# Extra dummy matmuls spread through the tensor engine's program, over embedding, attention, routing and the hand-over to the experts, to fill its idle gaps

A Trainium2 kernel in raw Bass, reviewed for correctness before it was run.

## The reference

~~~python
import numpy as np
import jax
import jax.numpy as jnp
def _softmax(x, axis=-1):
    return jax.nn.softmax(x, axis=axis)
def _gelu(x):
    return jax.nn.gelu(x, approximate=True)
def _silu(x):
    return jax.nn.silu(x)
def _sigmoid(x):
    return jax.nn.sigmoid(x)
def _layernorm(x, axis=-1, eps=1e-05):
    m = jnp.mean(x, axis=axis, keepdims=True)
    v = jnp.var(x, axis=axis, keepdims=True)
    return (x - m) / jnp.sqrt(v + eps)
def _scatter_add(tgt, idx, src, axis=0):
    return tgt.at[idx].add(src)
def _segment_sum(src, seg, n):
    return jax.ops.segment_sum(src, seg, n)
kernel_name = 'mk_vit_tower_cls_d1_tok_img768_r4_720362'
def setup_inputs(seed: int=0):
    np.random.seed(seed)
    _w = jnp.asarray
    def _rec_inputs():
        import jax
        import jax.numpy as jnp
        _rk = jax.random.key(seed)
        x = -0.00016672 + 0.999947 * jax.random.normal(jax.random.fold_in(_rk, 1), (16, 3, 96, 96), jnp.float32)
        cls_tok = 0.02 * jax.random.normal(jax.random.fold_in(_rk, 5), (1, 1, 192), jnp.float32)
        return (x, cls_tok)
    x, cls_tok = _rec_inputs()
    def _L0_tok_setup():
        import jax, jax.numpy as jnp
        import numpy as np
        IMAGE_SIZE = 96
        PATCH = 16
        EMBED = 192
        NUM_PATCHES = (IMAGE_SIZE // PATCH) ** 2
        PATCH_DIM = PATCH * PATCH * 3
        def _patchify(x, patch):
            b, c, h, w = x.shape
            nh, nw = (h // patch, w // patch)
            x = x.reshape(b, c, nh, patch, nw, patch)
            x = x.transpose(0, 2, 4, 1, 3, 5)
            return x.reshape(b, nh * nw, c * patch * patch)
        key = jax.random.key(seed)
        k1, k2, k3, k4, k5 = jax.random.split(key, 5)
        x = jax.random.normal(k1, (64, 3, IMAGE_SIZE, IMAGE_SIZE), dtype=jnp.float32)
        W_emb = jax.random.normal(k2, (PATCH_DIM, EMBED), dtype=jnp.float32) * 0.02
        b_emb = jnp.zeros((EMBED,), dtype=jnp.float32)
        pos_embedding = jax.random.normal(k3, (1, NUM_PATCHES + 1, EMBED), dtype=jnp.float32) * 0.02
        cls_token = jax.random.normal(k4, (1, 1, EMBED), dtype=jnp.float32) * 0.02
        return {'x': x, 'W_emb': W_emb, 'b_emb': b_emb, 'pos_embedding': pos_embedding, 'cls_token': cls_token}
    _L0_tok_all = _L0_tok_setup()
    _L0_tok_in = {k: v for k, v in _L0_tok_all.items() if k in ('W_emb', 'b_emb', 'pos_embedding', 'cls_token')}
    del _L0_tok_all
    def _L0_attn_setup():
        import jax, jax.numpy as jnp
        import numpy as np
        N_HEADS = 12
        WINDOW = 12
        STRIDE = 3
        N_ANCHORS = 12
        EPS = 1e-06
        def fmap(x):
            return jax.nn.elu(x) + 1.0
        def _local_band(q, k, v, window):
            B, H, S, D = q.shape
            w = min(window, S)
            half = w // 2
            k_pad = jnp.pad(k, ((0, 0), (0, 0), (half, half), (0, 0)))
            v_pad = jnp.pad(v, ((0, 0), (0, 0), (half, half), (0, 0)))
            q_f = fmap(q)
            k_f = fmap(k_pad)
            idx = jnp.arange(S)[:, None] + jnp.arange(w)[None, :]
            k_unf = k_f[:, :, idx, :]
            v_unf = v_pad[:, :, idx, :]
            qk = jnp.einsum('bhsd,bhswd->bhsw', q_f, k_unf)
            out = jnp.einsum('bhsw,bhswd->bhsd', qk, v_unf)
            norm = jnp.clip(qk.sum(-1, keepdims=True), 1e-06, None)
            return out / norm
        def _stride_band(q, k, v, stride):
            k_s = fmap(k[:, :, ::stride])
            v_s = v[:, :, ::stride]
            q_f = fmap(q)
            kv = jnp.einsum('bhsd,bhse->bhde', k_s, v_s)
            out = jnp.einsum('bhsd,bhde->bhse', q_f, kv)
            k_sum = k_s.sum(axis=2)
            norm = jnp.clip(jnp.einsum('bhsd,bhd->bhs', q_f, k_sum)[..., None], 1e-06, None)
            return out / norm
        def _global_band(q, k, v, anchor_q, n_heads, n_anchors):
            B, H, S, D = q.shape
            aq = anchor_q.reshape(1, n_heads, n_anchors, D)
            aq = jnp.broadcast_to(aq, (B, n_heads, n_anchors, D))
            aq_f = fmap(aq)
            k_f = fmap(k)
            kv = jnp.einsum('bhsd,bhse->bhde', k_f, v)
            anchor_out = jnp.einsum('bhad,bhde->bhae', aq_f, kv)
            k_sum = k_f.sum(axis=2)
            anchor_norm = jnp.clip(jnp.einsum('bhad,bhd->bha', aq_f, k_sum)[..., None], 1e-06, None)
            anchor_out = anchor_out / anchor_norm
            q_f = fmap(q)
            anchor_k = fmap(aq)
            qk = jnp.einsum('bhsd,bhad->bhsa', q_f, anchor_k)
            out = jnp.einsum('bhsa,bhae->bhse', qk, anchor_out)
            qk_sum = jnp.clip(qk.sum(-1, keepdims=True), 1e-06, None)
            return out / qk_sum
        key = jax.random.key(seed)
        ks = jax.random.split(key, 4)
        B, S, D = (4, 512, 192)
        x = jax.random.normal(ks[0], (B, S, D), dtype=jnp.float32)
        qkv_w = jax.random.normal(ks[1], (3 * D, D), dtype=jnp.float32) * 0.02
        out_w = jax.random.normal(ks[2], (D, D), dtype=jnp.float32) * 0.02
        anchor_q = jax.random.normal(ks[3], (1, N_ANCHORS, D), dtype=jnp.float32) * 0.02
        w_local = jnp.float32(1.0 / 2.0)
        w_stride = jnp.float32(1.0 / 3.0)
        w_global = jnp.float32(1.0 / 6.0)
        return {'x': x, 'qkv_w': qkv_w, 'out_w': out_w, 'anchor_q': anchor_q, 'w_local': w_local, 'w_stride': w_stride, 'w_global': w_global}
    _L0_attn_all = _L0_attn_setup()
    _L0_attn_in = {k: v for k, v in _L0_attn_all.items() if k in ('qkv_w', 'out_w', 'anchor_q', 'w_local', 'w_stride', 'w_global')}
    del _L0_attn_all
    def _L0_ffn_setup():
        import jax, jax.numpy as jnp
        import numpy as np
        B, T, DM, DF, E, K = (4, 256, 192, 768, 8, 2)
        key = jax.random.key(seed)
        k0, k1, k2, k3 = jax.random.split(key, 4)
        x = jax.random.normal(k0, (B, T, DM), jnp.float32)
        Wg = jax.random.normal(k1, (DM, E), jnp.float32) * 0.02
        W1 = jax.random.normal(k2, (E, DM, DF), jnp.float32) * 0.02
        b1 = jnp.zeros((E, DF), jnp.float32)
        W2 = jax.random.normal(k3, (E, DF, DM), jnp.float32) * 0.02
        b2 = jnp.zeros((E, DM), jnp.float32)
        return {'x': x, 'Wg': Wg, 'W1': W1, 'b1': b1, 'W2': W2, 'b2': b2}
    _L0_ffn_all = _L0_ffn_setup()
    _L0_ffn_in = {k: v for k, v in _L0_ffn_all.items() if k in ('Wg', 'W1', 'b1', 'W2', 'b2')}
    del _L0_ffn_all
    return {'x': x, 'cls_tok': cls_tok, 'L0_tok_W_emb': _L0_tok_in['W_emb'], 'L0_tok_b_emb': _L0_tok_in['b_emb'], 'L0_tok_pos_embedding': _L0_tok_in['pos_embedding'], 'L0_tok_cls_token': _L0_tok_in['cls_token'], 'L0_attn_qkv_w': _L0_attn_in['qkv_w'], 'L0_attn_out_w': _L0_attn_in['out_w'], 'L0_attn_anchor_q': _L0_attn_in['anchor_q'], 'L0_attn_w_local': _L0_attn_in['w_local'], 'L0_attn_w_stride': _L0_attn_in['w_stride'], 'L0_attn_w_global': _L0_attn_in['w_global'], 'L0_ffn_Wg': _L0_ffn_in['Wg'], 'L0_ffn_W1': _L0_ffn_in['W1'], 'L0_ffn_b1': _L0_ffn_in['b1'], 'L0_ffn_W2': _L0_ffn_in['W2'], 'L0_ffn_b2': _L0_ffn_in['b2']}
def reference(x, cls_tok, L0_tok_W_emb, L0_tok_b_emb, L0_tok_pos_embedding, L0_tok_cls_token, L0_attn_qkv_w, L0_attn_out_w, L0_attn_anchor_q, L0_attn_w_local, L0_attn_w_stride, L0_attn_w_global, L0_ffn_Wg, L0_ffn_W1, L0_ffn_b1, L0_ffn_W2, L0_ffn_b2):
    import jax
    import jax.numpy as jnp
    def _L0_tok_ref(x, W_emb, b_emb, pos_embedding, cls_token):
        import jax, jax.numpy as jnp
        import numpy as np
        IMAGE_SIZE = 96
        PATCH = 16
        EMBED = 192
        NUM_PATCHES = (IMAGE_SIZE // PATCH) ** 2
        PATCH_DIM = PATCH * PATCH * 3
        def _patchify(x, patch):
            b, c, h, w = x.shape
            nh, nw = (h // patch, w // patch)
            x = x.reshape(b, c, nh, patch, nw, patch)
            x = x.transpose(0, 2, 4, 1, 3, 5)
            return x.reshape(b, nh * nw, c * patch * patch)
        b = x.shape[0]
        patches = _patchify(x, PATCH)
        tok = jnp.einsum('bnd,de->bne', patches, W_emb) + b_emb
        cls = jnp.broadcast_to(cls_token, (b, 1, EMBED))
        tok = jnp.concatenate([cls, tok], axis=1)
        return tok + pos_embedding[:, :tok.shape[1], :]
    def _L0_attn_ref(x, qkv_w, out_w, anchor_q, w_local, w_stride, w_global):
        import jax, jax.numpy as jnp
        import numpy as np
        N_HEADS = 12
        WINDOW = 12
        STRIDE = 3
        N_ANCHORS = 12
        EPS = 1e-06
        def fmap(x):
            return jax.nn.elu(x) + 1.0
        def _local_band(q, k, v, window):
            B, H, S, D = q.shape
            w = min(window, S)
            half = w // 2
            k_pad = jnp.pad(k, ((0, 0), (0, 0), (half, half), (0, 0)))
            v_pad = jnp.pad(v, ((0, 0), (0, 0), (half, half), (0, 0)))
            q_f = fmap(q)
            k_f = fmap(k_pad)
            idx = jnp.arange(S)[:, None] + jnp.arange(w)[None, :]
            k_unf = k_f[:, :, idx, :]
            v_unf = v_pad[:, :, idx, :]
            qk = jnp.einsum('bhsd,bhswd->bhsw', q_f, k_unf)
            out = jnp.einsum('bhsw,bhswd->bhsd', qk, v_unf)
            norm = jnp.clip(qk.sum(-1, keepdims=True), 1e-06, None)
            return out / norm
        def _stride_band(q, k, v, stride):
            k_s = fmap(k[:, :, ::stride])
            v_s = v[:, :, ::stride]
            q_f = fmap(q)
            kv = jnp.einsum('bhsd,bhse->bhde', k_s, v_s)
            out = jnp.einsum('bhsd,bhde->bhse', q_f, kv)
            k_sum = k_s.sum(axis=2)
            norm = jnp.clip(jnp.einsum('bhsd,bhd->bhs', q_f, k_sum)[..., None], 1e-06, None)
            return out / norm
        def _global_band(q, k, v, anchor_q, n_heads, n_anchors):
            B, H, S, D = q.shape
            aq = anchor_q.reshape(1, n_heads, n_anchors, D)
            aq = jnp.broadcast_to(aq, (B, n_heads, n_anchors, D))
            aq_f = fmap(aq)
            k_f = fmap(k)
            kv = jnp.einsum('bhsd,bhse->bhde', k_f, v)
            anchor_out = jnp.einsum('bhad,bhde->bhae', aq_f, kv)
            k_sum = k_f.sum(axis=2)
            anchor_norm = jnp.clip(jnp.einsum('bhad,bhd->bha', aq_f, k_sum)[..., None], 1e-06, None)
            anchor_out = anchor_out / anchor_norm
            q_f = fmap(q)
            anchor_k = fmap(aq)
            qk = jnp.einsum('bhsd,bhad->bhsa', q_f, anchor_k)
            out = jnp.einsum('bhsa,bhae->bhse', qk, anchor_out)
            qk_sum = jnp.clip(qk.sum(-1, keepdims=True), 1e-06, None)
            return out / qk_sum
        B, S, D = x.shape
        H = N_HEADS
        hd = D // H
        qkv = (x @ qkv_w.T).reshape(B, S, 3, H, hd)
        qkv = jnp.transpose(qkv, (2, 0, 3, 1, 4))
        q, k, v = (qkv[0], qkv[1], qkv[2])
        wn = jax.nn.softmax(jnp.stack([w_local, w_stride, w_global]))
        wl, ws, wg = (wn[0], wn[1], wn[2])
        out_local = _local_band(q, k, v, WINDOW)
        out_stride = _stride_band(q, k, v, STRIDE)
        out_global = _global_band(q, k, v, anchor_q, H, N_ANCHORS)
        out = wl * out_local + ws * out_stride + wg * out_global
        out = jnp.transpose(out, (0, 2, 1, 3)).reshape(B, S, D)
        return out @ out_w.T
    def _L0_ffn_ref(x, Wg, W1, b1, W2, b2):
        import jax, jax.numpy as jnp
        import numpy as np
        B, T, DM, DF, E, K = (4, 256, 192, 768, 8, 2)
        m = x.shape[-1]
        xs = x.reshape(-1, m)
        S = xs.shape[0]
        n_exp = W1.shape[0]
        logits = xs @ Wg
        probs = jax.nn.softmax(logits, axis=-1)
        topv, topi = jax.lax.top_k(probs, K)
        cw = topv / jnp.sum(topv, axis=-1, keepdims=True)
        combine_weights = cw.T
        eid_flat = topi.T.reshape(-1)
        dispatch_mask = jnp.argsort(eid_flat)
        e_sorted = eid_flat[dispatch_mask]
        dispatched = xs[dispatch_mask % S]
        expert_outputs = jnp.zeros_like(dispatched)
        for e in range(n_exp):
            sel = (e_sorted == e)[:, None].astype(dispatched.dtype)
            h = jax.nn.relu(dispatched @ W1[e] + b1[e])
            expert_outputs = expert_outputs + sel * (h @ W2[e] + b2[e])
        rerouted = jnp.zeros((S * K, m), expert_outputs.dtype).at[dispatch_mask].set(expert_outputs)
        rerouted = rerouted.reshape(K, S, m)
        combined = jnp.einsum('ks,ksm->sm', combine_weights, rerouted)
        return combined.reshape(x.shape).astype(x.dtype)
    h = _L0_tok_ref(x, L0_tok_W_emb, L0_tok_b_emb, L0_tok_pos_embedding, L0_tok_cls_token)
    h = jnp.concatenate([jnp.broadcast_to(cls_tok, (h.shape[0], 1, h.shape[2])), h], axis=1)
    h = h + _L0_attn_ref(_layernorm(h, axis=-1), L0_attn_qkv_w, L0_attn_out_w, L0_attn_anchor_q, L0_attn_w_local, L0_attn_w_stride, L0_attn_w_global)
    h = h + _L0_ffn_ref(_layernorm(h, axis=-1), L0_ffn_Wg, L0_ffn_W1, L0_ffn_b1, L0_ffn_W2, L0_ffn_b2)
    return h
_drawn_inputs = setup_inputs
def setup_inputs(seed=0):
    import zlib
    import numpy as np
    out = dict(_drawn_inputs(seed))
    spreads = {'L0_tok_b_emb': (0.0, 0.1), 'L0_ffn_b1': (0.0, 0.1), 'L0_ffn_b2': (0.0, 0.1)}
    factors = {}
    for name, (base, spread) in spreads.items():
        noise = np.random.default_rng([zlib.crc32(name.encode()), seed]).standard_normal(out[name].shape)
        drawn = base * np.exp(spread * noise) if base else spread * noise
        out[name] = jnp.asarray(drawn.astype(out[name].dtype))
    for name, factor in factors.items():
        out[name] = (out[name] * factor).astype(out[name].dtype)
    return out
~~~

## The kernel before

This version passed the check below.

Parts that the change does not touch are left out, as marked.

~~~python
from contextlib import ExitStack
import numpy as np
import concourse.bass as bass
from concourse import mybir
F32 = mybir.dt.float32
F32R = mybir.dt.float32r
I32 = mybir.dt.int32
U32 = mybir.dt.uint32
ALU = mybir.AluOpType
ACT = mybir.ActivationFunctionType
AX = mybir.AxisListType
IMAGES = 16
CH, SIDE, PATCH = 3, 96, 16
GRID = SIDE // PATCH
D = 192
SEQ = GRID * GRID + 2
TOK = IMAGES * SEQ
PER = 3
GTOK = PER * SEQ
GROUPS = -(-IMAGES // PER)
HALF = D // 2
HEADS, HD = 12, 16
HH = HEADS // 2
ANCH = 12
HA = HH * ANCH
WIN, STRIDE = 12, 3
KS = 4
KCH = CH * PATCH * PATCH // 128
E, DF = 8, 768
FCH = DF // 128
TOP = 2
SLOTS = 128
REGION = -(-TOK // SLOTS)
EXTRA = (TOP * TOK - 1) // SLOTS
TILES = E + EXTRA
EMPTY = E * REGION
ROW = D + 2
PASS = DF // 2
AHEAD = 4
WARM = 10
HEAD = 128
TAIL = D - HEAD
BIAS_LO = 96
END = BIAS_LO + 1
NS = 6
EPS_LN = 1e-5
EPS_DEN = 1e-6
ROWS = IMAGES * GRID
def group(g):
    n = min(PER, IMAGES - PER * g)
    return g * GTOK, n * SEQ, n
CONSTS = {
    "ident": (128, 128),
    "band": (GTOK + 1, GTOK),
    "blk": (HALF, HALF),
    "ablk": (HA, HALF),
    "vmask": (GTOK, 2 * PER),
    "strided": (GTOK, GTOK),
    "tri": (GTOK, E * E),
    "before": (GTOK, GTOK),
    "region": (GTOK, E),
    "number": (128, GROUPS + 1),
    "repeat": (SEQ, GTOK),
    "expert": (1, E),
    "full": (1, E * (REGION - 1)),
    "tile": (1, EXTRA * E),
}
OFF = {}
_at = 0
for _n, (_p, _c) in CONSTS.items():
    OFF[_n] = _at
    _at += _c
CONST_COLS = _at
def constants():
    c = np.zeros((128, CONST_COLS), np.float32)
    def put(name, a):
        p, n = CONSTS[name]
        c[:p, OFF[name]:OFF[name] + n] = a.reshape(p, n)
    put("ident", np.eye(128))
    j, s = np.arange(GTOK)[:, None], np.arange(GTOK)[None, :]
    same = j // SEQ == s // SEQ
    band = same & (j >= s - WIN // 2) & (j < s + WIN - WIN // 2)
    pos = np.arange(GTOK) % SEQ
    padded = np.maximum(0, WIN // 2 - pos) + np.maximum(0, pos + (WIN - WIN // 2) - SEQ)
    put("band", np.concatenate([band, padded[None]], 0))
    h = np.arange(HALF) // HD
    put("blk", h[:, None] == h[None, :])
    put("ablk", (np.arange(HA) // ANCH)[:, None] == h[None, :])
    img = (np.arange(GTOK) // SEQ)[:, None] == np.arange(PER)[None, :]
    strided = img & ((np.arange(GTOK) % SEQ % STRIDE) == 0)[:, None]
    put("vmask", np.stack([strided, img], 1))
    put("strided", same & ((np.arange(GTOK) % SEQ % STRIDE) == 0)[:, None])
    e = np.arange(E)
    put("tri", np.broadcast_to((e[:, None] > e[None, :])[None], (GTOK, E, E)))
    put("before", j < s)
    put("region", np.broadcast_to(e * REGION * SLOTS, (GTOK, E)))
    put("number", np.concatenate([np.arange(128)[:, None] + np.arange(GROUPS) * GTOK,
                                  np.arange(128)[:, None] + TOK], 1))
    put("repeat", np.arange(SEQ)[:, None] == (np.arange(GTOK) % SEQ)[None, :])
    put("expert", e)
    put("full", np.broadcast_to(np.arange(1, REGION) * SLOTS, (E, REGION - 1)))
    put("tile", np.broadcast_to(np.arange(EXTRA)[:, None], (EXTRA, E)))
    return c
def build(nc, x, cls_tok, w_emb, b_emb, pos_emb, cls0, qkv_w, out_w, anchor_q, w_loc, w_str, w_glo,
          wg, w1, b1, w2, b2, consts, out):
    sent = nc.dram_tensor("sent", (EMPTY + 1, SLOTS, ROW), F32).ap()
    sums = nc.dram_tensor("sums", (TOK + SLOTS, D), F32).ap()
    halves = nc.dram_tensor("halves", (2, E, DF), F32).ap()
    with ExitStack() as ctx:
        def pool(stack):
            def sb(name, shape, dt=F32):
                return stack.enter_context(nc.sbuf_tensor(name, shape, dt))
            return sb
        def sem(name):
            return ctx.enter_context(nc.semaphore(name))
        ps = [ctx.enter_context(nc.psum_tensor(f"ps{i}", [128, 512], F32)) for i in range(8)]
# ... lines 117 to 122 left out
        epsv = sb("epsv", [GTOK, 1])
        ones = sb("ones", [GTOK, 128])
        lead = sb("lead", [1, 1])
        row = sb("row", [GTOK, GROUPS, TOP, ROW])
# ... lines 127 to 163 left out
        XW = PER * (GTOK + SEQ)
# ... lines 165 to 322 left out
        ac_v = sem("ac_v")
        ac_keys_turned = sem("ac_keys_turned")
        ac_local_queries = sem("ac_local_queries")
        ac_strided_queries = sem("ac_strided_queries")
# ... lines 327 to 363 left out
        def xhat_bank(g):
            return ps[7] if g >= 4 else ps[g % 2]
        def by_image(bank, n, imgs):
            return bank.rearrange("p (i t) -> p i t", i=2)[:, :, 0:n].rearrange("p i (b s) -> p i b s", s=SEQ)
        w1lo = w1s[:].bitcast(F32R)
        def patches_over(engine):
# ... lines 370 to 388 left out
            sp.dma_start(posa[1:SEQ, :], pos_emb[0]).then_inc(pos_in, 16)
            sp.dma_start(posb[1:2, :], cls0.rearrange("a b d -> (a b) d")).then_inc(pos_in, 16)
            sp.dma_start(posb[2:SEQ, :], b_emb.partition_broadcast(SEQ - 2)).then_inc(pos_in, 16)
            sp.dma_start(qkvw[:], qkv_w.rearrange("(r p) c -> p r c", p=HALF)).then_inc(qkvw_in, 16)
            sp.dma_start(outw[:], out_w.rearrange("(r p) c -> p r c", p=HALF)).then_inc(outw_in, 16)
            sp.dma_start(wgs[:], wg.rearrange("(i p) e -> p i e", p=HALF)).then_inc(wg_in, 16)
            sp.dma_start(b2s[:], b2).then_inc(wg_in, 16)
            sp.wait_ge(x_in[CH - 1], 16 * GRID)
            sp.wait_ge(wemb_in, 16)
            sp.dma_start(b1s[:], b1).then_inc(b1_in, 16)
            sp.dma_start(w1s[TAIL:END, :, 1, :], b1.partition_broadcast(END - TAIL)).then_inc(b1_in, 16)
            for e in range(0, E, 2):
                sp.dma_start(w1s[:, e:e + 2, 0], w1[e:e + 2, 0:HEAD].rearrange("e p f -> p e f")).then_inc(w1_in, 16)
                sp.dma_start(w1s[0:TAIL, e:e + 2, 1], w1[e:e + 2, HEAD:D].rearrange("e p f -> p e f")).then_inc(w1_in, 16)
            sp.wait_ge(gp_blank, 1)
            sp.dma_start(sent.rearrange("r p c -> p r c"),
                         blank[:].unsqueeze(1).broadcast_to([SLOTS, EMPTY + 1, ROW])).then_inc(sent_blank, 16)
            sp.dma_start(sums[TOK:], blank[:, 0:D]).then_inc(sums_in, 16)
            def load_w2(e):
                sp.dma_start(w2s[:, e], w2[e].rearrange("(k p) c -> p k c", p=128)).then_inc(w2_in, 16)
            for e in range(AHEAD):
                load_w2(e)
            sp.wait_ge(gp_bias_split, 2)
            sp.wait_ge(b1_in, 32)
            sp.dma_start(halves[0], b1hi[:].bitcast(F32)).then_inc(bias_out, 16)
            sp.dma_start(halves[1], b1lo[:].bitcast(F32)).then_inc(bias_out, 16)
            sp.wait_ge(bias_out, 32)
            sp.dma_start(w1s[TAIL:TAIL + 1, :, 1, :], halves[0:1]).then_inc(bias_in, 16)
            sp.dma_start(w1s[BIAS_LO:END, :, 1, :], halves[1:2]).then_inc(bias_in, 16)
            attention_over(sp)
            for e in range(AHEAD, E):
                load_w2(e)
            def repeat_high(e):
                sp.wait_ge(ac_w1_high, e + 1)
                sp.dma_start(w1hi[TAIL:128, e, 1, :].bitcast(F32), w1hi[0:TAIL, e, 1, :].bitcast(F32)).then_inc(dup_in, 16)
            for e in range(E - 2):
                repeat_high(e)
            sp.wait_ge(sent_in, 16 * TOP * GROUPS)
            def load_tile(j):
                if j < E:
                    source = sent[j * REGION]
                else:
                    place_of = sp.value_load(tab[0:1, 1, j - E:j - E + 1], min_val=0, max_val=EMPTY)
                    source = sent[bass.ds(place_of, 1)].rearrange("r p c -> (r p) c")
                sp.dma_start(xs[:, j % NS, 0:D], source[:, 0:D]).then_inc(xs_in[j % NS], 16)
                sp.dma_start(xs[:, j % NS, D:], source[:, HEAD:]).then_inc(xs_in[j % NS], 16)
            for j in range(NS):
                load_tile(j)
            for g in range(GROUPS):
                t0, n, _ = group(g)
                sp.wait_ge(dv_first, g + 1)
                sp.dma_start(sums[t0:t0 + n, :], first[0:n, g, :]).then_inc(sums_in, 16)
            for e in range(E - 2, E):
                repeat_high(e)
            sp.wait_ge(dv_tab, 1)
            for j in range(NS, TILES):
                sp.wait_ge(pe_tile_turned, j - NS + 1)
                sp.wait_ge(added, 16 * (j - NS + 1))
                load_tile(j)
            sp.wait_ge(added, 16 * TILES)
            flat = out.rearrange("b s d -> (b s) d")
            sp.dma_start(flat.rearrange("(q r) c -> q (r c)", q=IMAGES),
                         sums[0:TOK].rearrange("(q r) c -> q (r c)", q=IMAGES)).then_inc(out_done, 16)
            sp.wait_ge(out_done, 16)
        @block.tensor
        def _(pe):
            pe.wait_ge(dv_one, 1)
            for n in range(WARM):
                pe.matmul(ps[4][:, 0:128], ones[:], ones[:], start=True, stop=True)
            pe.wait_ge(ident_in, 16)
            def turn_patches(k):
                for wh in range(2):
                    u = 2 * k + wh
                    if wh:
                        pe.wait_ge(ac_patch_rows, k // 2 + 1)
                    else:
                        pe.wait_ge(dv_patch_rows, k // 2 + 1)
                    if u >= 4:
                        pe.wait_ge(ac_patches if wh else dv_patches, k - 1)
                    for w in range(3):
                        last = pe.transpose(ps[u % 4][:, w * ROWS:(w + 1) * ROWS],
                                            xr[:, 3 * wh + w, 8 * k:8 * k + 8, :].rearrange("p y x -> p (y x)"),
                                            ident[0:ROWS, 0:ROWS])
                    last.then_inc(pe_patch_turned, 1)
            def embed_part(g, k):
                t0, n, _ = group(g)
                ins = pe.matmul(ps[6 + g % 2][0:n, 0:D], xT[:, k, t0:t0 + n], wemb[:, k, :],
                                start=(k == 0), stop=(k == KCH - 1))
                if k == KCH - 1:
                    ins.then_inc(pe_embedded, 1)
            def first_parts(k):
                if k == 0:
                    pe.wait_ge(wemb_in, 16)
                    pe.wait_ge(dv_class_zero, 1)
                pe.wait_ge(dv_patches, k + 1)
                pe.wait_ge(ac_patches, k + 1)
                for g in range(2):
                    embed_part(g, k)
            for k in range(KCH):
                turn_patches(k)
                if k >= 2:
                    first_parts(k - 2)
            first_parts(KCH - 2)
            first_parts(KCH - 1)
            pe.wait_ge(consts_in, 16)
            pe.wait_ge(pos_in, 64)
            for k, part in enumerate((posa, posb)):
                last = pe.matmul(ps[5][0:GTOK, 0:D], const("repeat"), part[:], start=(k == 0), stop=(k == 1))
            last.then_inc(pe_base, 1)
            def turn_projections():
                pe.wait_ge(qkvw_in, 16)
                pe.wait_ge(ac_base, 1)
                for i in range(2):
                    for r3 in range(2):
                        for r in range(3):
                            last = pe.transpose(ps[2 + 2 * i + r3][0:HALF, r * HALF:(r + 1) * HALF],
                                                qkvw[:, 3 * r3 + r, i * HALF:(i + 1) * HALF], ident[0:HALF, 0:HALF])
                        last.then_inc(pe_weights_turned, 1)
            def turn_anchors():
                pe.wait_ge(outw_in, 16)
                pe.wait_ge(ac_weights, 3)
                for i in range(2):
                    for r in range(2):
                        last = pe.transpose(ps[4][0:HALF, (2 * i + r) * HALF:(2 * i + r + 1) * HALF],
                                            outw[:, r, i * HALF:(i + 1) * HALF], ident[0:HALF, 0:HALF])
                last.then_inc(pe_weights_turned, 1)
                pe.wait_ge(gp_anchors, 2)
                pe.wait_ge(ac_weights, 4)
                for i in range(2):
                    anchors = aqT[:, i].rearrange("p h d -> p (h d)")
                    pe.transpose(ps[5][0:HALF, i * HA:(i + 1) * HA], anchors, ident[0:HA, 0:HA])
                    last = pe.matmul(ps[5][0:GTOK, 160 + i * HALF:160 + (i + 1) * HALF], ones[0:HA, 0:GTOK], anchors,
                                     start=True, stop=True)
                last.then_inc(pe_weights_turned, 1)
            def embed(g):
                pe.wait_ge(dv_embedded, g - 1)
                for k in range(KCH):
                    embed_part(g, k)
            def xhat_turn(g):
                t0, n, _ = group(g)
                pe.wait_ge(dv_xhat, g + 1)
                if g >= 4:
                    pe.wait_ge(dv_embedded, GROUPS)
                    pe.wait_ge(ac_xhat_turned, g)
                elif g >= 2:
                    pe.wait_ge(ac_xhat_turned, g - 1)
                for i in range(2):
                    last = pe.transpose(xhat_bank(g)[0:HALF, i * GTOK:i * GTOK + n],
                                        xn[0:n, g, i * HALF:(i + 1) * HALF], ident[0:n, 0:n])
                last.then_inc(pe_xhat_turned, 1)
            turn_projections()
            xhat_turn(0)
            def project_qkv(g):
                t0, n, _ = group(g)
                if g == 0:
                    pe.wait_ge(ac_weights, 4)
                pe.wait_ge(ac_xhat_turned, g + 1)
                if g >= 2:
                    pe.wait_ge(ac_strided_queries, g - 1)
                elif g == 1:
                    pe.wait_ge(dv_features, 1)
                if g >= 1:
                    pe.wait_ge(ac_keys_turned, g)
                for i in range(2):
                    last = pe.matmul(ps[2][0:n, 0:2 * D], xhT[:, i, t0:t0 + n], wT[:, i, 0:2 * D],
                                     start=(i == 0), stop=(i == 1))
                last.then_inc(pe_qk, 1)
                for i in range(2):
                    last = pe.matmul(ps[3][0:n, 0:D], xhT[:, i, t0:t0 + n], wT[:, i, 2 * D:3 * D],
                                     start=(i == 0), stop=(i == 1))
                last.then_inc(pe_v, 1)
            def project_out(g):
                t0, n, _ = group(g)
                pe.wait_ge(ac_heads, g + 1)
                pe.wait_ge(ac_from_anchors, min(g + 2, GROUPS))
                for i in range(2):
                    last = pe.matmul(ps[0][0:n, 0:D], oT[:, g % 2, i, 0:n], woT[:, i, :], start=(i == 0), stop=(i == 1))
                last.then_inc(pe_projected, 1)
            def outputs(g, i):
                t0, n, imgs = group(g)
                w = max(n, HALF)
                pe.wait_ge(dv_keys_values, 4 * g + 4)
                pe.wait_ge(dv_windows, 4 * g + 4)
                pe.wait_ge(gp_head_values, HH * (g + 1))
                pe.wait_ge(ac_from_anchors, g + 1)
                if g >= 1:
                    pe.wait_ge(ac_heads, g)
                else:
                    pe.wait_ge(ac_xhat_turned, GROUPS)
                o = ps[7][0:HALF, i * GTOK:i * GTOK + w]
                for hh in range(HH):
                    pe.matmul(o, vexp[0:n, g % 2, i * HH + hh, :], at[0:n, g % 2, i * HH + hh, 0:w],
                              start=(hh == 0), stop=False, skip_group_check=True)
                for kind in range(2):
                    for b in range(imgs):
                        last = pe.matmul(o, kvb[:, g % 2, i, kind * PER + b, :],
                                         qx[:, g % 2, kind, i, b * GTOK:b * GTOK + w],
                                         start=False, stop=(kind == 1 and b == imgs - 1), skip_group_check=True)
                if i == 1:
                    last.then_inc(pe_heads, 1)
            def key_sums(g):
                t0, n, _ = group(g)
                pe.wait_ge(dv_features, g + 1)
                if g >= 1:
                    pe.wait_ge(dv_key_sums, g)
                else:
                    pe.wait_ge(ac_weights, 6)
                pe.matmul(ps[4][0:n, 0:D], band[:, 0:n], ktok[:, g % KS, :], start=True, stop=True)
                pe.matmul(ps[4][0:n, D:2 * D], strided[0:n, 0:n], ktok[0:n, g % KS, :], start=True, stop=True).then_inc(pe_key_sums, 1)
            def turn_keys(g):
                t0, n, _ = group(g)
                pe.wait_ge(ac_v, g + 1)
                for i in range(2):
                    last = pe.transpose(ps[3][0:HALF, i * GTOK:i * GTOK + n], ktok[0:n, g % KS, i * HALF:(i + 1) * HALF],
                                        ident[0:n, 0:n])
                last.then_inc(pe_keys_turned, 1)
            def turn_queries(g):
                t0, n, imgs = group(g)
                pe.wait_ge(dv_queries, g + 1)
# ... lines 608 to 622 left out
            def through_anchors(g):
# ... lines 624 to 632 left out
                for i in range(2):
                    pe.matmul(ps[0][0:HA, i * GTOK:i * GTOK + n], aq[:, i, :], qgT[:, g % 2, i, 0:n],
                              start=True, stop=True)
                for i in range(2):
                    last = pe.matmul(ps[0][0:HA, 256 + i * PER:256 + i * PER + imgs], aq[:, i, :], ksum[:, g, i, 0:imgs],
                                     start=True, stop=True)
                last.then_inc(pe_on_anchors, 1)
            def keys_values(g, m):
# ... lines 641 to 645 left out
                pe.matmul(ps[5][0:HALF, 0:imgs * HALF], ktok[0:n, g % KS, i * HALF:(i + 1) * HALF],
                          vm[0:n, g % 2, i, kind * PER:kind * PER + imgs, :],
                          start=True, stop=True).then_inc(pe_keys_values, 1)
            def scores(g, m):
                t0, n, _ = group(g)
                i = m // 2
                pe.wait_ge(ac_keys_turned, g + 1)
                pe.wait_ge(ac_local_queries, g + 1)
                if 4 * g + m >= 1:
                    pe.wait_ge(dv_windows, 4 * g + m)
                else:
                    pe.wait_ge(dv_embedded, GROUPS)
                pe.matmul(ps[6][0:n, 0:3 * n], kT[:, g % 3, i, 0:n],
                          qlb[:, g % 2, i, 3 * (m % 2):3 * (m % 2) + 3, 0:n],
                          start=True, stop=True).then_inc(pe_scores, 1)
            def from_anchors(g):
                t0, n, _ = group(g)
                pe.wait_ge(dv_anchored, 2 * (g + 1))
                for i in range(2):
                    last = pe.matmul(ps[0][0:HALF, i * GTOK:i * GTOK + n], aqT[:, i].rearrange("p h d -> p (h d)"),
                                     qas[:, g % 2, i, 0:n], start=True, stop=True)
                last.then_inc(pe_from_anchors, 1)
            def x2_turn(g):
                t0, n, _ = group(g)
                pe.wait_ge(dv_x2, g + 1)
                pe.wait_ge(ac_global_queries, min(g + 4, GROUPS))
                if g >= 1:
                    pe.wait_ge(dv_logits, g)
                for i in range(2):
                    last = pe.transpose(ps[1][0:HALF, i * GTOK:i * GTOK + n],
                                        row[0:n, g, 0, i * HALF:(i + 1) * HALF], ident[0:n, 0:n])
                last.then_inc(pe_x2_turned, 1)
            def logits(g):
                t0, n, _ = group(g)
                pe.wait_ge(ac_x2_turned, g + 1)
                for i in range(2):
                    last = pe.matmul(ps[1][0:n, 256:256 + E], x2T[:, g % 2, i, 0:n], wgs[:, i, :],
                                     start=(i == 0), stop=(i == 1))
                last.then_inc(pe_logits, 1)
            def places(g):
                t0, n, _ = group(g)
                pe.wait_ge(dv_both, 2 * g + 2)
                pe.wait_ge(dv_key_sums, GROUPS)
                if g >= 1:
                    pe.wait_ge(dv_places, g)
                pe.matmul(ps[4][0:n, 0:E], before[0:n, 0:n], both[0:n, g, :], start=True, stop=False)
                pe.matmul(ps[4][0:n, 0:E], ones[:, 0:n], run[:, g, :], start=False, stop=True).then_inc(pe_places, 1)
            def turn_combine(gs):
                pe.wait_ge(dv_combine, gs[-1] + 1)
                if gs[0] == 0:
                    pe.wait_ge(dv_keys_values, 4 * GROUPS)
                else:
                    pe.wait_ge(ac_combine_turned, 1)
                for g in gs:
                    n = group(g)[1]
                    last = pe.transpose(ps[5][0:E, (g - gs[0]) * GTOK:(g - gs[0]) * GTOK + n], comb[0:n, g, :], ident[0:n, 0:n])
                last.then_inc(pe_combine_turned, 1)
            def output_biases(gs):
                pe.wait_ge(ac_combine_turned, 1 if gs[0] == 0 else 2)
                if gs[0] == 0:
                    pe.wait_ge(dv_windows, 4 * GROUPS)
                    pe.wait_ge(ac_heads, GROUPS)
                else:
                    pe.wait_ge(dv_places, GROUPS)
                for g in gs:
                    t0, n, _ = group(g)
                    pe.matmul(ps[(6, 7, 4)[g // 2]][0:n, (g % 2) * 256:(g % 2) * 256 + D], cT[:, t0:t0 + n], b2s[:],
                              start=True, stop=True).then_inc(pe_out_bias, 1)
            for t in range(GROUPS + 5):
                if t == 3:
                    pe.wait_ge(wg_in, 32)
                if 0 <= t - 3 < GROUPS:
                    through_anchors(t - 3)
                for m in range(4):
                    if 0 <= t - 3 < GROUPS:
                        keys_values(t - 3, m)
                        scores(t - 3, m)
                    if m == 0 and 0 <= t - 1 < GROUPS:
                        key_sums(t - 1)
                        turn_keys(t - 1)
                    if m == 0 and 1 <= t < 4:
                        xhat_turn(t + 1)
                    if m == 1 and 0 <= t - 2 < GROUPS:
                        turn_queries(t - 2)
                    if m == 1 and t == 3:
                        xhat_turn(5)
                    if m < 2 and 0 <= t - 4 < GROUPS:
                        outputs(t - 4, m)
                    if m == 0 and t == GROUPS + 3:
                        x2_turn(GROUPS - 2)
                        places(GROUPS - 3)
                    if m == 2:
                        if 0 <= t - 3 < GROUPS:
                            from_anchors(t - 3)
                        if t - 5 == GROUPS - 1 or 0 <= t - 5 < GROUPS - 2:
                            x2_turn(t - 5)
                if 0 <= t - 5 < GROUPS:
                    logits(t - 5)
                if t - 5 == GROUPS - 1:
                    places(GROUPS - 2)
                    output_biases(range(4))
                if 0 <= t - 6 < GROUPS - 3:
                    places(t - 6)
                if 0 <= t - 4 < GROUPS:
                    project_out(t - 4)
                if t == GROUPS + 3:
                    turn_combine(range(4))
                if 1 <= t < GROUPS - 3:
                    embed(t + 3)
                if t < GROUPS:
                    project_qkv(t)
                if t == 0:
                    turn_anchors()
                    xhat_turn(1)
                    embed(2)
                    embed(3)
            places(GROUPS - 1)
            pe.matmul(ps[0][0:1, 0:E], ones[:, 0:1], run[:, GROUPS, :], start=True, stop=True).then_inc(pe_counts, 1)
            turn_combine(range(4, GROUPS))
            output_biases(range(4, GROUPS))
            def turn_tokens(j):
                pe.wait_ge(xs_in[j % NS], 32 * (j // NS + 1))
                if j >= 2:
                    pe.wait_ge(dv_x_low, j - 1)
                pe.transpose(ps[j % 2][:, 0:SLOTS], xs[:, j % NS, 0:HEAD], ident)
                pe.transpose(ps[j % 2][:, SLOTS:2 * SLOTS],
                             xs[:, j % NS, HEAD:D + TAIL],
                             ident).then_inc(pe_tile_turned, 1)
            def of_expert(weights, expert):
                return weights[:, bass.ds(expert, 1)].rearrange("p e f -> p (e f)")
            def hidden(j, expert):
                pe.wait_ge(ac_x_high, j + 1)
                pe.wait_ge(dv_x_low, j + 1)
                for c in range(2):
                    if j >= 1:
                        pe.wait_ge(dv_hidden if c else ac_hidden, j)
                    cols = slice(c * PASS, (c + 1) * PASS)
                    products = ((xhi[:, j % 2, 0, :], w1hi[:, :, 0, cols]),
                                (xlo[:, j % 2, :], w1hi[:, :, 0, cols]),
                                (xhi[:, j % 2, 0, :], w1lo[:, :, 0, cols]),
                                (xhi[:, j % 2, 1, :], w1hi[:, :, 1, cols]),
                                (xend[:, j % 2, :], w1lo[0:END, :, 1, cols]))
                    for n, (xx, ww) in enumerate(products):
                        last = pe.matmul(ps[2 + c][:, 0:PASS], xx, of_expert(ww, expert),
                                         start=(n == 0), stop=(n == len(products) - 1))
                    last.then_inc(pe_hidden, 1)
            def turn_hidden(j):
                if j >= 1:
                    pe.wait_ge(ac_hidden_turned, j)
                    pe.wait_ge(dv_hidden_turned, j)
                for c in range(2):
                    pe.wait_ge(dv_hidden if c else ac_hidden, j + 1)
                    for k in range(3):
                        last = pe.transpose(ps[4 + c][:, k * 128:(k + 1) * 128],
                                            hid[:, (3 * c + k) * 128:(3 * c + k + 1) * 128], ident)
                    last.then_inc(pe_hidden_turned, 1)
            def answers(j, expert):
                if j >= 2:
                    pe.wait_ge(ac_answers, j - 1)
                pe.wait_ge(ac_hidden_turned, j + 1)
                pe.wait_ge(dv_hidden_turned, j + 1)
                for k in range(FCH):
                    last = pe.matmul(ps[6 + j % 2][:, 0:D], hidT[:, k, :],
                                     of_expert(w2s[:, :, k, :], expert),
                                     start=(k == 0), stop=(k == FCH - 1))
                last.then_inc(pe_answers, 1)
            pe.wait_ge(dv_count, 1)
            turn_tokens(0)
            turn_tokens(1)
            pe.wait_ge(gp_own, 1)
            pe.wait_ge(bias_in, 32)
            experts = {}
            for j in range(TILES + 1):
                if j < E:
                    pe.wait_ge(ac_w1_high, j + 1)
                    pe.wait_ge(dv_w1_low, j + 1)
                    pe.wait_ge(dup_in, 16 * (j + 1))
                    experts[j] = pe.value_load(own[0:1, j:j + 1], min_val=0, max_val=E - 1)
                elif j < TILES:
                    if j == E:
                        pe.wait_ge(dv_tab, 1)
                    experts[j] = pe.value_load(tab[0:1, 0, j - E:j - E + 1], min_val=0, max_val=E - 1)
                if j < TILES:
                    hidden(j, experts[j])
                if j == 1:
                    pe.wait_ge(w2_in, 16 * E)
                if j >= 1:
# ... lines 833 to 840 left out
        def _(ve):
            links = [0]
            def link(ins):
                links[0] += 1
                ins.then_inc(dv, 1)
                ve.wait_ge(dv, links[0])
            ve.memset(ones[:], 1.0).then_inc(dv_one, 1)
            ve.memset(posb[0:1, :], 0.0).then_inc(dv_posb_zero, 1)
            ve.memset(xT[:].rearrange("p k (b s) -> p k b s", s=SEQ)[:, :, :, 0:2], 0.0).then_inc(dv_class_zero, 1)
# ... lines 850 to 926 left out
            def image_key_sums(g):
                t0, n, imgs = group(g)
                ve.wait_ge(ac_keys_turned, g + 1)
                ve.tensor_reduce(ksum[:, g, :, 0:imgs], kT[:, g % 3, :, 0:n].rearrange("p i (b s) -> p i b s", s=SEQ),
                                 AX.X, ALU.add).then_inc(dv_image_sums, 1)
# ... lines 932 to 1018 left out
            for t in range(GROUPS + 5):
# ... lines 1020 to 1024 left out
                for m in range(4):
# ... lines 1026 to 1028 left out
                    if m == 0:
# ... lines 1030 to 1033 left out
                        if 0 <= t - 5 < GROUPS - 2:
                            tokens_out(t - 5)
                    if m == (1 if t == 3 else 0) and 0 <= t - 1 < GROUPS:
                        scaled_queries(t - 1)
                        image_key_sums(t - 1)
                    if m == 1 and 0 <= t - 6 < GROUPS - 3:
                        route(t - 6)
                    if m == 1 and 0 <= t - 7 < GROUPS - 4:
                        send(t - 7)
                if t == GROUPS + 3:
# ... lines 1044 to 1075 left out
            attention_over(ve)
            link(ve.tensor_scalar(xend[TAIL:BIAS_LO], ones[TAIL:BIAS_LO, 0:2].unsqueeze(2).broadcast_to([BIAS_LO - TAIL, 2, SLOTS]),
                                  0.0, None, ALU.mult))
            for r in (TAIL, BIAS_LO):
                link(ve.tensor_copy(xend[r:r + 1], ones[r:r + 1, 0:2].unsqueeze(2).broadcast_to([1, 2, SLOTS])))
            def weights_low(e):
                ve.wait_ge(ac_w1_high, e + 1)
# ... lines 1083 to 1089 left out
            weights_low(1)
            count, start, end, rest = (tiles[:, k, :] for k in range(4))
            link(ve.tensor_tensor(full[:], counts[:].unsqueeze(2).broadcast_to([1, E, REGION - 1]),
                                  const("full").rearrange("p (e r) -> p e r", e=E), ALU.is_gt))
            link(ve.tensor_reduce(count, full[:], AX.X, ALU.add))
            link(ve.tensor_tensor(ge[:, 0, 0:E, :], count.unsqueeze(1).broadcast_to([1, E, E]),
                                  tri[0:1].rearrange("p (a b) -> p a b", a=E), ALU.mult))
            link(ve.tensor_reduce(start, ge[:, 0, 0:E, :], AX.X, ALU.add))
            link(ve.tensor_tensor(end, start, count, ALU.add))
            link(ve.tensor_scalar(rest, count, -1.0, float(REGION), ALU.mult, ALU.add))
            number = const("tile").rearrange("p (j e) -> p j e", e=E)
            link(ve.tensor_tensor(ge[:, 0], number, end.unsqueeze(1).broadcast_to([1, EXTRA, E]), ALU.is_ge))
# ... lines 1102 to 1135 left out
        def _(ac):
# ... lines 1137 to 1141 left out
            ac.wait_ge(dv_one, 1)
            ac.activation(lead[:], ones[0:1, 0:1], ACT.Exp)
            ac.wait_ge(dv_class_zero, 1)
            for c in range(CH):
# ... lines 1146 to 1225 left out
            for t in range(GROUPS + 5):
                if 0 <= t - 1 < GROUPS:
# ... lines 1228 to 1231 left out
                    ac.activation(kT[:, (t - 1) % 3, :, 0:n],
                                  ps[3][0:HALF, 0:2 * GTOK].rearrange("p (i t) -> p i t", i=2)[:, :, 0:n], ACT.Copy).then_inc(ac_keys_turned, 1)
                if 1 <= t < 4:
                    xhat_out(t + 1)
# ... lines 1236 to 1390 left out
_INS = ["x", "cls_tok", "L0_tok_W_emb", "L0_tok_b_emb", "L0_tok_pos_embedding", "L0_tok_cls_token",
        "L0_attn_qkv_w", "L0_attn_out_w", "L0_attn_anchor_q", "L0_attn_w_local", "L0_attn_w_stride",
        "L0_attn_w_global", "L0_ffn_Wg", "L0_ffn_W1", "L0_ffn_b1", "L0_ffn_W2", "L0_ffn_b2"]
def kernel(**inputs):
# ... lines 1395 to 1398 left out
    for name in _INS:
        a = np.ascontiguousarray(inputs[name])
        arrays[f"in_{name}"] = a
        args.append(nc.dram_tensor(f"in_{name}", a.shape, mybir.dt.from_np(a.dtype), kind="ExternalInput").ap())
    arrays["in_constants"] = constants()
    args.append(nc.dram_tensor("in_constants", (128, CONST_COLS), F32, kind="ExternalInput").ap())
    args.append(nc.dram_tensor("out", (IMAGES, SEQ, D), F32, kind="ExternalOutput").ap())
# ... lines 1406 to 1409 left out
~~~

## The change

The tensor engine idles at several points while other engines or DMAs catch up, and after such a gap its clock falls back to half rate. A helper, `hold_clock(bank, count)`, issues matmuls of the tile of ones with itself into a PSUM bank that is meant to be idle at that moment, and nobody reads the product. The initial burst grows from 10 to 30, and shorter bursts go into the patch, projection, attention, routing and pre-expert gaps. One wait on `ac_keys_turned` is added so that bank 3 can serve as the scratch bank late in the loop.

~~~diff
--- before.py
+++ after.py
@@ -36,9 +36,9 @@
 EMPTY = E * REGION
 ROW = D + 2
 PASS = DF // 2
 AHEAD = 4
-WARM = 10
+WARM = 30
 HEAD = 128
 TAIL = D - HEAD
 BIAS_LO = 96
 END = BIAS_LO + 1
@@ -451,11 +451,13 @@
                          sums[0:TOK].rearrange("(q r) c -> q (r c)", q=IMAGES)).then_inc(out_done, 16)
             sp.wait_ge(out_done, 16)
         @block.tensor
         def _(pe):
+            def hold_clock(bank, count):
+                for _ in range(count):
+                    pe.matmul(bank[:, 0:128], ones[:], ones[:], start=True, stop=True)
             pe.wait_ge(dv_one, 1)
-            for n in range(WARM):
-                pe.matmul(ps[4][:, 0:128], ones[:], ones[:], start=True, stop=True)
+            hold_clock(ps[4], WARM)
             pe.wait_ge(ident_in, 16)
             def turn_patches(k):
                 for wh in range(2):
                     u = 2 * k + wh
@@ -485,10 +487,14 @@
                 for g in range(2):
                     embed_part(g, k)
             for k in range(KCH):
                 turn_patches(k)
+                if k == 1:
+                    hold_clock(ps[4], 10)
                 if k >= 2:
                     first_parts(k - 2)
+                if k == 3:
+                    hold_clock(ps[4], 4)
             first_parts(KCH - 2)
             first_parts(KCH - 1)
             pe.wait_ge(consts_in, 16)
             pe.wait_ge(pos_in, 64)
@@ -536,9 +542,11 @@
                     last = pe.transpose(xhat_bank(g)[0:HALF, i * GTOK:i * GTOK + n],
                                         xn[0:n, g, i * HALF:(i + 1) * HALF], ident[0:n, 0:n])
                 last.then_inc(pe_xhat_turned, 1)
             turn_projections()
+            hold_clock(ps[6], 7)
             xhat_turn(0)
+            hold_clock(ps[6], 2)
             def project_qkv(g):
                 t0, n, _ = group(g)
                 if g == 0:
                     pe.wait_ge(ac_weights, 4)
@@ -716,11 +724,19 @@
                     pe.wait_ge(wg_in, 32)
                 if 0 <= t - 3 < GROUPS:
                     through_anchors(t - 3)
                 for m in range(4):
+                    if t == 3 and m == 2:
+                        hold_clock(ps[4], 6)
+                    if t == GROUPS + 2:
+                        if m == 0:
+                            pe.wait_ge(ac_keys_turned, GROUPS)
+                        hold_clock(ps[3], 2)
                     if 0 <= t - 3 < GROUPS:
                         keys_values(t - 3, m)
                         scores(t - 3, m)
+                    if m == 0 and t == 2:
+                        hold_clock(ps[5], 4)
                     if m == 0 and 0 <= t - 1 < GROUPS:
                         key_sums(t - 1)
                         turn_keys(t - 1)
                     if m == 0 and 1 <= t < 4:
@@ -728,21 +744,27 @@
                     if m == 1 and 0 <= t - 2 < GROUPS:
                         turn_queries(t - 2)
                     if m == 1 and t == 3:
                         xhat_turn(5)
+                    if m == 0 and t == GROUPS + 3:
+                        hold_clock(ps[3], 2)
                     if m < 2 and 0 <= t - 4 < GROUPS:
                         outputs(t - 4, m)
                     if m == 0 and t == GROUPS + 3:
                         x2_turn(GROUPS - 2)
+                        hold_clock(ps[3], 2)
                         places(GROUPS - 3)
+                    if m == 2 and t == GROUPS + 4:
+                        hold_clock(ps[3], 7)
                     if m == 2:
                         if 0 <= t - 3 < GROUPS:
                             from_anchors(t - 3)
                         if t - 5 == GROUPS - 1 or 0 <= t - 5 < GROUPS - 2:
                             x2_turn(t - 5)
                 if 0 <= t - 5 < GROUPS:
                     logits(t - 5)
                 if t - 5 == GROUPS - 1:
+                    hold_clock(ps[3], 3)
                     places(GROUPS - 2)
                     output_biases(range(4))
                 if 0 <= t - 6 < GROUPS - 3:
                     places(t - 6)
@@ -758,12 +780,15 @@
                     turn_anchors()
                     xhat_turn(1)
                     embed(2)
                     embed(3)
+            hold_clock(ps[3], 6)
             places(GROUPS - 1)
             pe.matmul(ps[0][0:1, 0:E], ones[:, 0:1], run[:, GROUPS, :], start=True, stop=True).then_inc(pe_counts, 1)
+            hold_clock(ps[3], 8)
             turn_combine(range(4, GROUPS))
             output_biases(range(4, GROUPS))
+            hold_clock(ps[3], 22)
             def turn_tokens(j):
                 pe.wait_ge(xs_in[j % NS], 32 * (j // NS + 1))
                 if j >= 2:
                     pe.wait_ge(dv_x_low, j - 1)
~~~

## The check

The check is the build for the chip, then a run in the instruction-level simulator with its race detector on. The run must end, and the outputs must be finite and agree with the reference within bounds. The ways it can end:

A. it passes
B. a data race: two accesses to the same memory (SBUF, PSUM or DRAM) that nothing orders, a PSUM bank conflict among them
C. a semaphore race: a wait that different increments can meet, or an increment or clear that is not ordered with a wait and can change what the wait sees
D. deadlock or hang: instructions wait on each other for ever, whether the build finds the cycle, the simulator stops, or the run times out
E. NaN or inf turns up in an output or on the way
F. wrong values: finite, but they differ from the reference by more than the check allows
G. a read of memory that was never written or still holds another tile's data, or an access out of bounds
H. the build refuses the kernel: no space, an operand or instruction that the hardware rules do not allow, or a check of the builder such as low-precision accumulation
I. the chip stops the program with an error

## The review, before the run

The mathematics is untouched. The risk is the scratch bank. Every burst writes all 128 partitions and columns 0:128 with 114.0 (`ones` has GTOK = 114 rows). Tensor-engine order covers earlier tensor-engine writes only. It does not cover a vector or scalar read of the bank that is still to come. For each burst, the last reader must be known to have finished.

**Bank 4, start and patch phase (30, 10, 4).** `turn_patches` uses banks 0–3, `embed_part` uses 6 and 7, and the base uses 5. Nobody reads bank 4 before `turn_projections` writes it. Safe.

**Bank 6, 7 matmuls after `turn_projections()`.** `first_parts` accumulates group 0's embedding in `ps[6 + g % 2]`, rows 0:114, columns 0:192, and signals `pe_embedded`. The reader is the vector engine, which signals `dv_embedded`; `embed(2)`, the next real writer of the bank, waits `pe.wait_ge(dv_embedded, g - 1)`, that is 1.

Between the last `first_parts` and this burst the tensor engine waits only on `consts_in`, `pos_in`, `qkvw_in` and `ac_base`. None of these says that the vector engine has read bank 6. `ac_base` points the other way: the base leaves bank 5 through the scalar engine, and the embedding is presumably added to that copy, so the vector read becomes ready at the same signal that frees the tensor engine. Twelve transposes separate them in time, but no semaphore does. The first wait that implies the read, `dv_xhat >= 1`, sits inside `xhat_turn(0)`, after the burst. This is an unordered write against a read of columns 0:128.

**Bank 6, 2 matmuls after `xhat_turn(0)`.** `dv_xhat >= 1` follows the read of group 0, and `embed(2)` comes later. Safe.

**Bank 5, 4 matmuls at t = 2.** The anchors' results there are covered by `ac_weights >= 6`, waited in `key_sums(0)` at t = 1. `keys_values` first writes the bank at t = 3. Safe if the scalar engine is the only reader.

**Bank 4, 6 matmuls at t = 3, m = 2.** At m = 0 of this trip `key_sums(2)` fills columns 0:384 for the vector engine. The next writer would wait `dv_key_sums >= 3`; the burst does not. The visible vector-engine facts by then are `dv_windows >= 1`, `dv_queries >= 2` and `dv_xhat >= 6`.

The vector program runs `scaled_queries(2)`, the likely reader, at m = 1 when t = 3, after that trip's earlier work. None of those counts then proves the read. If the burst lands first, 114s replace real key sums. The reader's body is hidden, so this site is slightly less certain than bank 6.

**Bank 3, t = 8 onward.** The last real use before the experts is `turn_keys(5)`. Its scalar copy gives `ac_keys_turned` = 6, and the new `pe.wait_ge(ac_keys_turned, GROUPS)` covers it. The later bursts follow in program order, and `hidden(0)` overwrites the bank with `start=True`. Safe.

**Accumulation bits.** `start=True` clears the bank's written-bits, but no burst falls inside an open group in its own bank. `embed_part` groups are open in 6 and 7 while the bursts use 4, and `outputs` completes its bank-7 group within each call.

**Semaphores.** The bursts increment nothing. The one new wait has target 6, and six groups each increment it once. No cycle arises.

**Shapes, reads, numerics.** Operands are `ones[:]` behind `dv_one`, with the same fp32 form as the old warm-up. Scratch values are finite.

The Trainium skill's PSUM page says that engines must be kept apart by bank and quadrant, and that a collision is not arbitrated. An elapsed-time gap is therefore no substitute for a wait. Least trusted is `hold_clock(ps[6], 7)`, then `hold_clock(ps[4], 6)`. Bank 0 or 1 would have been free at the first site, since `first_parts(KCH - 1)` already waits for every patch copy.

Chances: A 11%, B 80%, C 1%, D 1%, E 1%, F 4%, G 1%, H 1%, I 0%.

Forecast: B.

## The result

The version failed with a data race.

~~~text
PsumBankConflict: PSUM bank conflict (core 0): DVE READ(ps6) and the earlier PE WRITE(ps6) both use PSUM bank 6, partitions 0-31, and nothing orders them: the earlier instruction is PE instruction #109 and engine DVE is only synchronized with PE instructions through #94. Two engines may not access one 2048-byte PSUM bank within the same 32-partition quadrant at the same time, reads included and whether or not their bytes overlap (here partitions 0-127 on PE and 0-113 on DVE): the bank is one single-ported RAM per partition and the hardware does not arbitrate. On trn2 the NEFF runs to completion and NRT reports TRAINIUM_NC_ERROR_TYPE_PSUM_COLLISION (NRT_EXEC_COMPLETED_WITH_ERR, code 1004), a colliding read can return corrupted data and a colliding Activation or DVE write is mostly dropped; measured for every pairing of a PE write, an Activation read or write and a DVE read or write in one block, clean across quadrants and across banks. Order the two with a semaphore wait, or put them on different banks. (neuron-cc's scheduler fences such pairs, in a pass concourse does not run; Tile serializes the accesses to each PSUM bank.)
Prior Instruction I-498 :  PE Matmult out=[dt.float32@ps6_set:[[512, 128], [1, 128]]] in=[dt.float32@ones_set:[[128, 114], [1, 128]], dt.float32@ones_set:[[128, 114], [1, 128]]] start_tensor_calc=True stop_tensor_calc=True tile_size=(128, 128) tile_position=(0, 0) 
Current Instruction I-3325 : DVE TensorTensor wait:S[pe_embedded]>=1 out=[dt.float32@h_set:[[1152, 114], [1, 192]]] in=[dt.float32@ps6_set:[[512, 114], [1, 192]], dt.float32@hbase_set:[[192, 114], [1, 192]]] op=AluOpType.add  update:S[dv_embedded]++1
~~~

## The repair

A later version passed the same check. Against the failing version:

~~~diff
--- before.py
+++ after.py
@@ -537,21 +537,21 @@
                     pe.wait_ge(dv_embedded, GROUPS)
                     pe.wait_ge(ac_xhat_turned, g)
                 elif g >= 2:
                     pe.wait_ge(ac_xhat_turned, g - 1)
                 for i in range(2):
                     last = pe.transpose(xhat_bank(g)[0:HALF, i * GTOK:i * GTOK + n],
                                         xn[0:n, g, i * HALF:(i + 1) * HALF], ident[0:n, 0:n])
                 last.then_inc(pe_xhat_turned, 1)
             turn_projections()
-            hold_clock(ps[6], 7)
+            hold_clock(ps[1], 7)
             xhat_turn(0)
-            hold_clock(ps[6], 2)
+            hold_clock(ps[1], 2)
             def project_qkv(g):
                 t0, n, _ = group(g)
                 if g == 0:
                     pe.wait_ge(ac_weights, 4)
                 pe.wait_ge(ac_xhat_turned, g + 1)
                 if g >= 2:
                     pe.wait_ge(ac_strided_queries, g - 1)
                 elif g == 1:
                     pe.wait_ge(dv_features, 1)
@@ -719,20 +719,18 @@
                     t0, n, _ = group(g)
                     pe.matmul(ps[(6, 7, 4)[g // 2]][0:n, (g % 2) * 256:(g % 2) * 256 + D], cT[:, t0:t0 + n], b2s[:],
                               start=True, stop=True).then_inc(pe_out_bias, 1)
             for t in range(GROUPS + 5):
                 if t == 3:
                     pe.wait_ge(wg_in, 32)
                 if 0 <= t - 3 < GROUPS:
                     through_anchors(t - 3)
                 for m in range(4):
-                    if t == 3 and m == 2:
-                        hold_clock(ps[4], 6)
                     if t == GROUPS + 2:
                         if m == 0:
                             pe.wait_ge(ac_keys_turned, GROUPS)
                         hold_clock(ps[3], 2)
                     if 0 <= t - 3 < GROUPS:
                         keys_values(t - 3, m)
                         scores(t - 3, m)
                     if m == 0 and t == 2:
                         hold_clock(ps[5], 4)
~~~

## Which parts matter

Each of these was run through the same check:

- only the part of the repair at lines 546 to 548 (from `hold_clock(ps[6], 7)`) of the failing version: failed with a data race, as before
- only the part of the repair at lines 728 to 729 (from `if t == 3 and m == 2:`) of the failing version: failed with a data race, as before

## Why

The fault is a scratch bank that still held a result another engine had not read. `hold_clock(ps[6], 7)` stands directly after `turn_projections()` and writes all 128 partitions and columns 0:128 of bank 6. That bank holds group 0's embedding: `embed_part` accumulates into `ps[6 + g % 2]`, rows 0:114, columns 0:192.

The order on the tensor engine is as follows.

1. `first_parts(KCH - 1)` runs `embed_part(0, 5)`, which stops the group and raises `pe_embedded` to 1. `embed_part(1, 5)` follows in bank 7.
2. Two matmuls put the base into bank 5.
3. `turn_projections` waits for `qkvw_in` and `ac_base`, then issues twelve transposes into banks 2 to 5.
4. `hold_clock(ps[6], 7)` runs with no wait of its own.
5. `xhat_turn(0)` waits for `dv_xhat`.

The reader is the vector instruction in the message. It waits for `S[pe_embedded]>=1`, adds `ps6_set` to `hbase_set`, and raises `dv_embedded`. Its wait ties it to step 1, and the message says that the vector engine is synchronized with the tensor engine only through #94, before the write at #109.

No wait of the tensor engine between steps 1 and 4 says that this read is done, so write and read are unordered both ways. The message records the matmul as the earlier access, and its two `ones_set` operands identify it as a `hold_clock` matmul.

It must belong to the burst of seven. The burst of two comes after the wait on `dv_xhat`, and the normalised tokens are made from the embedding that this read produces. How the tool numbers instructions is not shown, so which of the seven is #109 is left open.

There is a second fault of the same kind. At t = 3, m = 0, `key_sums(2)` fills bank 4, columns 0:384. At m = 2 of the same trip `hold_clock(ps[4], 6)` writes columns 0:128. The program's own rule for writing that bank again is `pe.wait_ge(dv_key_sums, g)`, which at `key_sums(3)` means 3. The burst had no such wait.

The runs of parts show that both count. With only lines 546 to 548 changed, the check still failed with a data race. With only lines 728 to 729 removed, it failed too. Both together pass.

Moving the burst of seven to `ps[1]` is a cure. Bank 1 was last filled by `turn_patches`, and `first_parts(KCH - 1)` has already waited for `dv_patches` and `ac_patches` at 6, so every patch copy is finished. The next real writer, `xhat_turn(1)`, comes later in tensor-engine order.

Moving the burst of two looks unnecessary for the race. It was not run apart from the burst of seven.

Removing the bank 4 burst also cures its race, at the price of the filler there. Keeping it behind `pe.wait_ge(dv_key_sums, 3)` should restore the order (not run), provided that the vector program, whose lines are left out, reaches that count without a later tensor instruction; it might also stall the tensor engine.

The remaining bursts in banks 3, 4 and 5, and the new wait on `ac_keys_turned`, are unchanged in the passing version and had no part in the failure.

The evidence leaves one more thing open. The message for the bank 4 race is not printed, so its reader is inferred from `dv_key_sums`.

## On a chip

Yes, it could do harm: the Trainium skill's PSUM page says that a tensor-engine write and a vector read in one bank and quadrant at once raise a collision error (status 1004) and that the reader mostly gets wrong data. Even without an overlap in time, the code shows that a burst landing first replaces columns 0:128 of group 0's embedding with 114.0. Which order a chip would take was not run.

## The review in hindsight

The review was right. The deciding step was to list the tensor engine's waits between the last `first_parts` and the burst (`consts_in`, `pos_in`, `qkvw_in`, `ac_base`) and find that none implies the vector engine's read of bank 6.

Its guess that the embedding is added to the copied base is borne out by the message, where the read takes `ps6_set` and `hbase_set` together.

It also named the second site, `hold_clock(ps[4], 6)`, by comparing it with the wait that the bank's next real writer uses. The runs of parts confirm that a second race remains once the bank 6 bursts are moved.

Its remark that bank 0 or 1 was free at the first site matches the repair, which took bank 1. The bursts it cleared in banks 3, 4 (patch phase) and 5 stand unchanged in the passing version. Its list of vector counts at the bank 4 site leaves out `dv_features` >= 3, `dv_key_sums` >= 2 and `dv_embedded` >= 6. All three are waited before `key_sums(2)` writes the bank, so none proves the read and the conclusion stands.

## What to carry to other kernels

When dummy work is added that writes a PSUM bank, treat each insertion as a real writer of that bank. Find, for each other engine, its last access to what the bank holds and the wait, already passed, that proves the access is over, and look for an accumulation group still open there. A good test is the wait that the bank's next real writer uses: if the dummy write comes before it, something else must give the same order, and a stretch of intervening instructions does not. Check every insertion, because here two sites were at fault and repairing either one alone still failed.
